# Pool-queue wait placement around the indirect gathers and scatters of the expert-tile combine stage

A Trainium2 kernel in raw Bass, reviewed for correctness before it was run.

## The reference

~~~python
import numpy as np
import jax
import jax.numpy as jnp
def _softmax(x, axis=-1):
    return jax.nn.softmax(x, axis=axis)
def _gelu(x):
    return jax.nn.gelu(x, approximate=True)
def _silu(x):
    return jax.nn.silu(x)
def _sigmoid(x):
    return jax.nn.sigmoid(x)
def _layernorm(x, axis=-1, eps=1e-05):
    m = jnp.mean(x, axis=axis, keepdims=True)
    v = jnp.var(x, axis=axis, keepdims=True)
    return (x - m) / jnp.sqrt(v + eps)
def _scatter_add(tgt, idx, src, axis=0):
    return tgt.at[idx].add(src)
def _segment_sum(src, seg, n):
    return jax.ops.segment_sum(src, seg, n)
kernel_name = 'mk_xattn_ffn_d1_seqx_r4_a5bc08'
def setup_inputs(seed: int=0):
    np.random.seed(seed)
    _w = jnp.asarray
    def _rec_inputs():
        import jax
        import jax.numpy as jnp
        _rk = jax.random.key(seed)
        x = -0.000917 + 0.9994 * jax.random.normal(jax.random.fold_in(_rk, 1), (8, 256, 256), jnp.float32)
        _lenS = 256 - jax.random.randint(jax.random.fold_in(_rk, 7), (8,), 0, max(1, 256 // 4) + 1, jnp.int32)
        _lenS2 = 77 - jax.random.randint(jax.random.fold_in(_rk, 8), (8,), 0, max(1, 77 // 4) + 1, jnp.int32)
        _ctx_1024P = jax.random.normal(jax.random.fold_in(_rk, 11), (8, 16, 256), jnp.float32)
        _ctx_1024c = jax.random.dirichlet(jax.random.fold_in(_rk, 511), 0.3 * jnp.ones((16,), jnp.float32), (8, 77))
        _ctx_1024t = jnp.einsum('bsk,bkd->bsd', _ctx_1024c, _ctx_1024P)
        _ctx_1024t = _ctx_1024t * jax.lax.rsqrt(jnp.mean(jnp.square(_ctx_1024t)) + 1e-12) * 0.953939
        ctx_1024 = 0.000579855 + 1.00008 * (_ctx_1024t + 0.3 * jax.random.normal(jax.random.fold_in(_rk, 611), (8, 77, 256), jnp.float32))
        _validS = jnp.arange(256)[None, :] < _lenS[:, None]
        _validS2 = jnp.arange(77)[None, :] < _lenS2[:, None]
        _causal = jnp.tril(jnp.ones((256, 256), dtype=bool))
        mask_Bx1xSxS2_ik1 = jnp.where(jnp.broadcast_to(_validS2[:, None, None, :], (8, 1, 256, 77)), 1, 0).astype(jnp.int32)
        return (x, ctx_1024, mask_Bx1xSxS2_ik1)
    x, ctx_1024, mask_Bx1xSxS2_ik1 = _rec_inputs()
    def _L0_xattn_setup():
        import jax, jax.numpy as jnp
        import numpy as np
        B, S, D, H = (2, 512, 256, 16)
        HD = D // H
        SCALE = HD ** (-0.5)
        key = jax.random.key(seed)
        ks = jax.random.split(key, 12)
        def lin(kw, kb):
            w = jax.random.normal(kw, (D, D), jnp.float32) * D ** (-0.5)
            b = jax.random.normal(kb, (D,), jnp.float32) * 0.01
            return (w, b)
        Wq, bq = lin(ks[0], ks[1])
        Wk, bk = lin(ks[2], ks[3])
        Wv, bv = lin(ks[4], ks[5])
        Wo, bo = lin(ks[6], ks[7])
        q = jax.random.normal(ks[8], (B, S, D), jnp.float32)
        k = jax.random.normal(ks[9], (B, S, D), jnp.float32)
        v = jax.random.normal(ks[10], (B, S, D), jnp.float32)
        mask = jax.random.randint(ks[11], (B, 1, S, S), 0, 2, jnp.int32)
        return {'q': q, 'k': k, 'v': v, 'mask': mask, 'Wq': Wq, 'bq': bq, 'Wk': Wk, 'bk': bk, 'Wv': Wv, 'bv': bv, 'Wo': Wo, 'bo': bo}
    _L0_xattn_all = _L0_xattn_setup()
    _L0_xattn_in = {k: v for k, v in _L0_xattn_all.items() if k in ('Wq', 'bq', 'Wk', 'bk', 'Wv', 'bv', 'Wo', 'bo')}
    del _L0_xattn_all
    def _L0_ffn_setup():
        import jax, jax.numpy as jnp
        import numpy as np
        E = 16
        H = 256
        F = 512
        TOP_K = 1
        B, S = (2, 256)
        key = jax.random.key(seed)
        ks = jax.random.split(key, 7)
        s = 0.02
        return {'hidden_states': jax.random.normal(ks[0], (B, S, H), jnp.float32), 'w_router': jax.random.normal(ks[1], (E, H), jnp.float32) * s, 'gate_up_proj': jax.random.normal(ks[2], (E, H, 2 * F), jnp.float32) * s, 'down_proj': jax.random.normal(ks[3], (E, F, H), jnp.float32) * s, 'w_gate': jax.random.normal(ks[4], (F, H), jnp.float32) * s, 'w_up': jax.random.normal(ks[5], (F, H), jnp.float32) * s, 'w_down': jax.random.normal(ks[6], (H, F), jnp.float32) * s}
    _L0_ffn_all = _L0_ffn_setup()
    _L0_ffn_in = {k: v for k, v in _L0_ffn_all.items() if k in ('w_router', 'gate_up_proj', 'down_proj', 'w_gate', 'w_up', 'w_down')}
    del _L0_ffn_all
    return {'x': x, 'ctx_1024': ctx_1024, 'mask_Bx1xSxS2_ik1': mask_Bx1xSxS2_ik1, 'L0_xattn_Wq': _L0_xattn_in['Wq'], 'L0_xattn_bq': _L0_xattn_in['bq'], 'L0_xattn_Wk': _L0_xattn_in['Wk'], 'L0_xattn_bk': _L0_xattn_in['bk'], 'L0_xattn_Wv': _L0_xattn_in['Wv'], 'L0_xattn_bv': _L0_xattn_in['bv'], 'L0_xattn_Wo': _L0_xattn_in['Wo'], 'L0_xattn_bo': _L0_xattn_in['bo'], 'L0_ffn_w_router': _L0_ffn_in['w_router'], 'L0_ffn_gate_up_proj': _L0_ffn_in['gate_up_proj'], 'L0_ffn_down_proj': _L0_ffn_in['down_proj'], 'L0_ffn_w_gate': _L0_ffn_in['w_gate'], 'L0_ffn_w_up': _L0_ffn_in['w_up'], 'L0_ffn_w_down': _L0_ffn_in['w_down']}
def reference(x, ctx_1024, mask_Bx1xSxS2_ik1, L0_xattn_Wq, L0_xattn_bq, L0_xattn_Wk, L0_xattn_bk, L0_xattn_Wv, L0_xattn_bv, L0_xattn_Wo, L0_xattn_bo, L0_ffn_w_router, L0_ffn_gate_up_proj, L0_ffn_down_proj, L0_ffn_w_gate, L0_ffn_w_up, L0_ffn_w_down):
    import jax
    import jax.numpy as jnp
    def _L0_xattn_ref(q, k, v, mask, Wq, bq, Wk, bk, Wv, bv, Wo, bo):
        import jax, jax.numpy as jnp
        import numpy as np
        B, S, D, H = (2, 512, 256, 16)
        HD = D // H
        SCALE = HD ** (-0.5)
        b = q.shape[0]
        def proj(x, W, bias):
            y = x @ W.T + bias
            return y.reshape(b, -1, H, HD).transpose(0, 2, 1, 3)
        qh, kh, vh = (proj(q, Wq, bq), proj(k, Wk, bk), proj(v, Wv, bv))
        scores = jnp.einsum('bhqd,bhkd->bhqk', qh, kh) * SCALE
        scores = jnp.where(mask == 0, jnp.float32(-1000000000.0), scores)
        attn = jax.nn.softmax(scores, axis=-1)
        out = jnp.einsum('bhqk,bhkd->bhqd', attn, vh)
        out = out.transpose(0, 2, 1, 3).reshape(b, -1, H * HD)
        return out @ Wo.T + bo
    def _L0_ffn_ref(hidden_states, w_router, gate_up_proj, down_proj, w_gate, w_up, w_down):
        import jax, jax.numpy as jnp
        import numpy as np
        E = 16
        H = 256
        F = 512
        TOP_K = 1
        B, S = (2, 256)
        b, s, h = hidden_states.shape
        x = hidden_states.reshape(-1, h)
        logits = x @ w_router.T
        _, top_idx = jax.lax.top_k(logits, TOP_K)
        mask = jax.nn.one_hot(top_idx, E, dtype=logits.dtype).sum(axis=1)
        scores = jax.nn.sigmoid(logits) * mask
        masked_inputs = scores.T[:, :, None] * x[None, :, :]
        gate_up = jnp.einsum('eth,ehf->etf', masked_inputs, gate_up_proj)
        gate, up = jnp.split(gate_up, 2, axis=-1)
        expert_out = jnp.einsum('etf,efh->eth', up * jax.nn.silu(gate), down_proj)
        shared = jax.nn.silu(x @ w_gate.T) * (x @ w_up.T) @ w_down.T
        out = shared + expert_out.sum(axis=0)
        return out.reshape(b, s, h)
    x = x + _L0_xattn_ref(_layernorm(x, axis=-1), ctx_1024, ctx_1024, mask_Bx1xSxS2_ik1, L0_xattn_Wq, L0_xattn_bq, L0_xattn_Wk, L0_xattn_bk, L0_xattn_Wv, L0_xattn_bv, L0_xattn_Wo, L0_xattn_bo)
    x = x + _L0_ffn_ref(_layernorm(x, axis=-1), L0_ffn_w_router, L0_ffn_gate_up_proj, L0_ffn_down_proj, L0_ffn_w_gate, L0_ffn_w_up, L0_ffn_w_down)
    return x
_drawn_inputs = setup_inputs
def setup_inputs(seed=0):
    import zlib
    import numpy as np
    out = dict(_drawn_inputs(seed))
    spreads = {}
    factors = {'L0_xattn_bq': 8.0,
     'L0_xattn_bk': 8.0,
     'L0_xattn_bv': 5.759,
     'L0_xattn_bo': 6.361,
     'L0_ffn_w_router': 6.727,
     'L0_ffn_gate_up_proj': 6.474,
     'L0_ffn_down_proj': 6.462,
     'L0_ffn_w_gate': 2.747,
     'L0_ffn_w_up': 2.697,
     'L0_ffn_w_down': 2.694}
    for name, (base, spread) in spreads.items():
        noise = np.random.default_rng([zlib.crc32(name.encode()), seed]).standard_normal(out[name].shape)
        drawn = base * np.exp(spread * noise) if base else spread * noise
        out[name] = jnp.asarray(drawn.astype(out[name].dtype))
    for name, factor in factors.items():
        out[name] = (out[name] * factor).astype(out[name].dtype)
    return out
~~~

## The kernel before

This version passed the check below.

Parts that the change does not touch are left out, as marked.

~~~python
from contextlib import ExitStack
import concourse.bass as bass
from concourse import mybir
F32 = mybir.dt.float32
F16 = mybir.dt.float16
BF16 = mybir.dt.bfloat16
I32 = mybir.dt.int32
ALU = mybir.AluOpType
ACT = mybir.ActivationFunctionType
AX_X = mybir.AxisListType.X
P = 128
EPS = 1e-5
MASKED = -1000000000.0
VISIBLE = 3e38
T_LAG = 3
V_LAG = 4
NBUF = 4
def xattn_moe(nc, x, ctxT, mask, wqkvoT, qkbias, vobias, wrT, wguT, wdT, wexp, out):
    B, S, D = x.shape
    K = ctxT.shape[3]
    DC = D // P
    QT = S // P
    T = B * S
    NTT = T // P
    H = 16
    HD = D // H
    HC = H // DC
    HU = HC // 2
    VP = 3
    VW = VP * HD + 1
    SCALE = HD ** -0.5
    E = wrT.shape[2]
    FF = wdT.shape[1] * P
    FC = FF // P
    NT = NTT + E - 1
    UB = QT * H // HU
    UT = UB // QT
    assert UB == 8 and DC == 2 and QT == 2 and E == 16 and NTT == 16 and FC == 4 and B == 8
    ctx = ExitStack()
    with ctx:
        def sb(name, shape, dt=F32):
            return ctx.enter_context(nc.sbuf_tensor(name, shape, dt))
        def sem(name):
            return ctx.enter_context(nc.semaphore(name))
        slots_in = nc.dram_tensor("slots_in", [NT * P, D + 1], F32, kind="Internal").ap()
        base = nc.dram_tensor("base", [T, D], F32, kind="Internal").ap()
        ps = ctx.enter_context(nc.psum_tensor("ps", [P, 8, 512], F32))
        bank_s, bank_pt, bank_o, bank_m = (0, 1), (2, 3), (4, 5), (6, 7)
        bank_g, bank_u, bank_d, bank_x = (0, 1), (2, 3), (4, 5), (6, 7)
        bank_cnt, bank_l = 4, 5
        ident = sb("ident", [P, P])
        ones = sb("ones", [P, P])
        before = sb("before", [P, P])
        headblk = sb("headblk", [P, HC])
        neghalf = sb("neghalf", [P, QT])
        ident16 = sb("ident16", [P, P], F16)
        carrier = sb("carrier", [1, 1])
        no_token = sb("no_token", [P, D + 1])
        rank_rev = sb("rank_rev", [P, E])
        tile_lo = sb("tile_lo", [P, NTT])
        tile_no = sb("tile_no", [1, NT])
        w_qkvo = sb("w_qkvo", [P, 4, DC, D])
        b_qk = sb("b_qk", [P, 2, DC])
        bq_scaled = sb("bq_scaled", [P, DC])
        b_vo = sb("b_vo", [P, 2, D])
        w_r = sb("w_r", [P, DC, E])
        w_gu = sb("w_gu", [P, DC, 2 * FF])
        w_d = sb("w_d", [P, FC, D])
        x_in = [sb(f"x_in{s}", [P, QT, D]) for s in range(2)]
        ctx_in = [sb(f"ctx_in{s}", [P, DC, K]) for s in range(2)]
        mask_in = [sb(f"mask_in{s}", [P, QT, K], I32) for s in range(2)]
        cap = [sb(f"cap{s}", [P, QT, K]) for s in range(2)]
        seen = sb("seen", [P, QT, K])
        bn6 = sb("bn6", [P, QT, 6])
        mv = sb("mv", [P, QT, 2])
        var_eps = sb("var_eps", [P, QT])
        rstd = sb("rstd", [P, QT])
        xn = sb("xn", [P, QT, D])
        xnT = sb("xnT", [P, DC, S])
        qT = [sb(f"qT{s}", [P, DC, S]) for s in range(2)]
        kT = sb("kT", [P, DC, K])
        kblk = [sb(f"kblk{s}", [P, DC, HC, K]) for s in range(2)]
        val = sb("val", [K, D])
        val_left = [sb(f"val_left{i}", [K, D]) for i in range(VP - 2)]
        vals = [sb(f"vals{s}", [K, H, VW], BF16) for s in range(2)]
        prob = [sb(f"prob{s}", [P, HU, K]) for s in range(4)]
        prob_hi = [sb(f"prob_hi{s}", [P, HU, K], F16) for s in range(4)]
        prob_lo = [sb(f"prob_lo{s}", [P, HU, K], F16) for s in range(4)]
        top = [sb(f"top{s}", [P, HU]) for s in range(4)]
        probT = [sb(f"probT{s}", [K, 2, HU, P], F16) for s in range(2)]
        rden = [sb(f"rden{s}", [P, HC]) for s in range(2)]
        att_sum = [sb(f"att_sum{s}", [P, HC, HD]) for s in range(2)]
        att = sb("att", [P, QT, D])
        attT = sb("attT", [P, DC, S])
        x1 = sb("x1", [P, NTT, D])
        bn6b = sb("bn6b", [P, QT, 6])
        mvb = sb("mvb", [P, QT, 2])
        var_eps2 = sb("var_eps2", [P, QT])
        rstd2 = sb("rstd2", [P, QT])
        xn2 = sb("xn2", [P, NTT, D + 1])
        xn2T = sb("xn2T", [P, DC, T])
        logits = sb("logits", [P, NTT, E])
        top_l = sb("top_l", [P, NTT])
        pick = sb("pick", [P, NTT, E])
        top_w = sb("top_w", [P, NTT])
        onehot = sb("onehot", [P, NTT, E])
        eneg = sb("eneg", [P, NTT])
        eneg1 = sb("eneg1", [P, NTT])
        score = sb("score", [P, NTT])
        tot = sb("tot", [P, E, NTT])
        upto = sb("upto", [P, E, NTT])
        prev = sb("prev", [P, E, NTT])
        n_e = sb("n_e", [P, E])
        over = sb("over", [P, E, NTT])
        tiles_e = sb("tiles_e", [P, E])
        upto_e = sb("upto_e", [P, E])
        prev_e = sb("prev_e", [P, E])
        adj = sb("adj", [P, E])
        off = sb("off", [P, NTT, E])
        slot_f = sb("slot_f", [P, NTT])
        slot = sb("slot", [P, NTT], I32)
        le = sb("le", [1, NT, E])
        tile_e_f = sb("tile_e_f", [1, NT])
        tile_w = sb("tile_w", [1, NT], I32)
        act_g = [sb(f"act_g{s}", [P, 512]) for s in range(2)]
        hT = [sb(f"hT{s}", [P, FC, S]) for s in range(2)]
        w_e = [sb(f"w_e{s}", [P, DC * 2 * FF + FC * D]) for s in range(NBUF)]
        xs = [sb(f"xs{s}", [P, D + 1]) for s in range(NBUF)]
        token = [sb(f"token{s}", [P, 1], I32) for s in range(NBUF)]
        xb = [sb(f"xb{s}", [P, D]) for s in range(2)]
        xsT = [sb(f"xsT{s}", [P, DC, P]) for s in range(2)]
        ys = [sb(f"ys{s}", [P, D]) for s in range(2)]
        w_attn_in, w_attn_rest_in, w_ffn_in = sem("w_attn_in"), sem("w_attn_rest_in"), sem("w_ffn_in")
        in_ready = [sem(f"in_ready{s}") for s in range(2)]
        const_base, const_ready, bq_ready, const_dve = sem("const_base"), sem("const_ready"), sem("bq_ready"), sem("const_dve")
        ln_step, ve_ready, rstd_ready, xn_ready = sem("ln_step"), sem("ve_ready"), sem("rstd_ready"), sem("xn_ready")
        xres_ready, seen_ready, cap_ready = sem("xres_ready"), sem("seen_ready"), sem("cap_ready")
        hi_ready, lo_ready, val_ready, val_step, vals_ready, att_summed = (sem(n) for n in (
            "hi_ready", "lo_ready", "val_ready", "val_step", "vals_ready", "att_summed"))
        kv_psum, kv_out, kblk_ready = sem("kv_psum"), sem("kv_out"), sem("kblk_ready")
        xnT_psum, xnT_out, q_psum, q_out = sem("xnT_psum"), sem("xnT_out"), sem("q_psum"), sem("q_out")
        s_psum, s_masked, s_top, s_shifted = sem("s_psum"), sem("s_masked"), sem("s_top"), sem("s_shifted")
        exp_done, pt_psum, pt_out, pv_done = sem("exp_done"), sem("pt_psum"), sem("pt_out"), sem("pv_done")
        rden_ready, att_ready = sem("rden_ready"), sem("att_ready")
        attT_psum, attT_out, y_psum, x1_added = sem("attT_psum"), sem("attT_out"), sem("y_psum"), sem("x1_added")
        ln2_step, ve2_ready, rstd2_ready, xn2_ready = sem("ln2_step"), sem("ve2_ready"), sem("rstd2_ready"), sem("xn2_ready")
        xn2T_psum, xn2T_out, l_psum = sem("xn2T_psum"), sem("xn2T_out"), sem("l_psum")
        route_step, top_ready, eneg_ready, onehot_ready = sem("route_step"), sem("top_ready"), sem("eneg_ready"), sem("onehot_ready")
        xs_ready, cnt_psum, slot_ready, tile_e_ready = sem("xs_ready"), sem("cnt_psum"), sem("slot_ready"), sem("tile_e_ready")
        zero_ready, slots_zeroed, scattered = sem("zero_ready"), sem("slots_zeroed"), sem("scattered")
        gu_psum, silu_done, h_ready, d_psum, shared_added = sem("gu_psum"), sem("silu_done"), sem("h_ready"), sem("d_psum"), sem("shared_added")
        we_in = [sem(f"we_in{s}") for s in range(NBUF)]
        xs_in = [sem(f"xs_in{s}") for s in range(NBUF)]
        xsT_psum, xsT_out, egu_psum, esilu_done = sem("xsT_psum"), sem("xsT_out"), sem("egu_psum"), sem("esilu_done")
        eh_ready, ed_psum, ys_ready = sem("eh_ready"), sem("ed_psum"), sem("ys_ready")
        ys_out = [sem(f"ys_out{s}") for s in range(2)]
        xb_in = [sem(f"xb_in{s}") for s in range(2)]
        token_ready, base_stored, xb_init = sem("token_ready"), sem("base_stored"), sem("xb_init")
        block = ctx.enter_context(nc.Block())
        def batches(eng, body):
            body(0, 0, 0)
            body(0, 1, 1)
            with eng.Fori(1, B // 2 - 1) as i:
                body(i, 0, None)
                body(i, 1, None)
            body(B // 2 - 1, 0, B - 2)
            body(B // 2 - 1, 1, B - 1)
        def unit_at(q, s, k):
            if k >= 0:
                return q, s, k
            return (q, 0, k + UB) if s else (q - 1, 1, k + UB)
        def slot_tiles(eng, body):
            for j in range(NBUF):
                body(0, j, j)
            with eng.Fori(1, NT // NBUF) as i:
                for r in range(NBUF):
                    body(i, r, None)
            for j in range(NBUF * (NT // NBUF), NT):
                body(j // NBUF, j % NBUF, j)
        @block.sync
        def _(sp):
            def load_batch(b):
                s = b % 2
# ... lines 184 to 222 left out
            for g in range(B - 2):
                store_base(g)
            sp.wait_ge(scattered, 16 * NTT)
            for j in range(NBUF):
                load_rows(j, j)
            for g in range(B - 2, B):
                store_base(g)
            full = (NT - NBUF) // NBUF
            with sp.Fori(0, full) as i:
                for s in range(NBUF):
                    load_tile(NBUF * i + (NBUF + s), s)
            for s in range((NT - NBUF) % NBUF):
                load_tile(NBUF * (full + 1) + s, s)
        @block.gpsimd
        def _(pool):
            pool.memset(no_token[:, 0:D], 0.0).then_inc(zero_ready, 1)
            pool.iota(no_token[:, D:D + 1], pattern=[[0, 1]], base=T, channel_multiplier=1,
                      allow_small_or_imprecise_dtypes=True).then_inc(zero_ready, 1)
            pool.iota(xn2[:, :, D], pattern=[[P, NTT]], base=0, channel_multiplier=1,
                      allow_small_or_imprecise_dtypes=True).then_inc(zero_ready, 1)
            pool.memset(ident[:, :], 0.0).then_inc(const_base, 1)
            pool.memset(ones[:, :], 1.0).then_inc(const_base, 1)
            pool.memset(neghalf[:, :], -0.5).then_inc(const_ready, 1)
            pool.wait_ge(const_base, 2)
            pool.affine_select(out=ident[:, :], in_=ident[:, :], compare_op=ALU.not_equal, fill=1.0,
                               base=0, pattern=[[-1, P]], channel_multiplier=1).then_inc(const_ready, 1)
            pool.affine_select(out=before[:, :], in_=ones[:, :], compare_op=ALU.is_gt, fill=0.0,
                               base=0, pattern=[[1, P]], channel_multiplier=-1).then_inc(const_ready, 1)
            pool.affine_select(out=headblk[:, :], in_=ones[:, 0:HC], compare_op=ALU.is_ge, fill=0.0,
                               base=0, pattern=[[-HD, HC]], channel_multiplier=1).then_inc(const_base, 1)
            pool.wait_ge(const_base, 3)
            pool.affine_select(out=headblk[:, :], in_=headblk[:, :], compare_op=ALU.is_gt, fill=0.0,
                               base=HD, pattern=[[HD, HC]], channel_multiplier=-1).then_inc(const_ready, 1)
            pool.iota(rank_rev[:, :], pattern=[[-1, E]], base=E, channel_multiplier=0,
                      allow_small_or_imprecise_dtypes=True).then_inc(const_ready, 1)
            pool.iota(tile_lo[:, :], pattern=[[P, NTT]], base=0, channel_multiplier=0,
                      allow_small_or_imprecise_dtypes=True).then_inc(const_ready, 1)
            pool.iota(tile_no[:, :], pattern=[[1, NT]], base=0, channel_multiplier=0,
                      allow_small_or_imprecise_dtypes=True).then_inc(const_ready, 1)
            for s in range(2):
                pool.memset(vals[s][:, :, VP * HD:VW], 1.0).then_inc(const_ready, 1)
            pool.wait_ge(zero_ready, 3)
            pool.wait_ge(const_ready, 9)
            pool.tensor_copy(ident16[:, :], ident[:, :]).then_inc(const_ready, 1)
            pool.wait_ge(w_attn_in, 48)
            pool.wait_ge(const_ready, 10)
            pool.tensor_scalar(bq_scaled[:, :], b_qk[:, 0, :], SCALE, None, ALU.mult).then_inc(bq_ready, 1)
            def rstd_first(q, s):
                pool.wait_ge(ve_ready, 2 * q + (s + 1))
                pool.tensor_tensor(rstd[:, :], var_eps[:, :], neghalf[:, 0:QT], ALU.pow).then_inc(rstd_ready, 1)
            def rstd_second(q, s):
                pool.wait_ge(ve2_ready, 2 * q + (s + 1))
                pool.tensor_tensor(rstd2[:, :], var_eps2[:, :], neghalf[:, 0:QT], ALU.pow).then_inc(rstd2_ready, 1)
            def keep_residual(q, s):
                b = 2 * q + s
                pool.tensor_tensor(x1[:, bass.ds(QT * b, QT), :], x_in[s][:, :, :],
                                   b_vo[:, 1:2, :].to_broadcast([P, QT, D]), ALU.add).then_inc(xres_ready, 1)
            def spread_keys(q, s, c):
                b = 2 * q + s
                if c == 0:
                    pool.wait_ge(kv_out, DC * (b + 1))
                pool.tensor_tensor(kblk[s][:, c], kT[:, c:c + 1, :].to_broadcast([P, HC, K]),
                                   headblk[:, :].rearrange("p (h o) -> p h o", o=1).to_broadcast([P, HC, K]),
                                   ALU.mult).then_inc(kblk_ready, 1)
            def split_values(q, s, n, step):
                b = 2 * q + s
                part = lambda i: vals[s][:, :, i * HD:(i + 1) * HD]
                left = [val, *val_left]
                heads = lambda a: a[:, :].rearrange("k (h d) -> k h d", h=H)
                if step == 0:
                    pool.wait_ge(val_ready, b + 1)
                    if n not in (0, 1):
                        pool.wait_ge(pv_done, UB * (b - 1))
                    pool.tensor_tensor(part(0), heads(left[0]), heads(no_token[0:K, 0:D]), ALU.add).then_inc(val_step, 1)
                    pool.wait_ge(val_step, 3 * b + 1)
                    pool.tensor_tensor(heads(left[1]), heads(left[0]), part(0), ALU.subtract).then_inc(val_step, 1)
                else:
                    pool.wait_ge(val_step, 3 * b + 2)
                    pool.tensor_tensor(part(1), heads(left[1]), heads(no_token[0:K, 0:D]), ALU.add).then_inc(val_step, 1)
                    pool.wait_ge(val_step, 3 * b + 3)
                    pool.tensor_tensor(part(2), heads(left[1]), part(1), ALU.subtract).then_inc(vals_ready, 1)
            def shift(q, s, k):
                pool.wait_ge(s_top, UB * (2 * q + s) + (k + 1))
                pool.tensor_tensor(prob[k % 4][:, :, :], prob[k % 4][:, :, :],
                                   top[k % 4][:, :].rearrange("p (h o) -> p h o", o=1).to_broadcast([P, HU, K]),
                                   ALU.subtract).then_inc(s_shifted, 1)
            def low_part(q, s, k):
                pool.wait_ge(hi_ready, UB * (2 * q + s) + (k + 1))
                pool.tensor_tensor(prob_lo[k % 4][:, :, :], prob[k % 4][:, :, :], prob_hi[k % 4][:, :, :],
                                   ALU.subtract).then_inc(lo_ready, 1)
            def batch(q, s, n):
                nq, ns = (q + 1, 0) if s else (q, 1)
                for k in range(UB):
                    if k == 0 and n != B - 1:
                        rstd_first(nq, ns)
                    if k == 2 and n not in (0, 1):
                        rstd_second(q - 1, s)
                    shift(q, s, k)
                    if k >= 1 or n != 0:
                        low_part(*unit_at(q, s, k - 1))
                    if n == B - 1:
                        continue
                    if k in (2, 3):
                        spread_keys(nq, ns, k - 2)
                    if k == 4:
                        keep_residual(nq, ns)
                    if k in (5, 6):
                        split_values(nq, ns, None if n is None else n + 1, k - 5)
            rstd_first(0, 0)
            for c in range(DC):
                spread_keys(0, 0, c)
            keep_residual(0, 0)
            split_values(0, 0, 0, 0)
            split_values(0, 0, 0, 1)
            batches(pool, batch)
            low_part(B // 2 - 1, 1, UB - 1)
            rstd_second(B // 2 - 1, 0)
            rstd_second(B // 2 - 1, 1)
            pool.wait_ge(slot_ready, 1)
            pool.wait_ge(slots_zeroed, 16)
            pool.wait_ge(xs_ready, NTT)
            for t in range(NTT):
                pool.indirect_dma_start(slots_in, bass.IndirectOffsetOnAxis(ap=slot[:, t:t + 1], axis=0),
                                        xn2[:, t, :], None).then_inc(scattered, 16)
            tokens = out.rearrange("b s d -> (b s) d")
            def gather_base(j, s):
                pool.wait_ge(token_ready, j + 1)
                pool.wait_ge(base_stored, 16 * B)
                pool.indirect_dma_start(xb[s % 2][:, :], None, base, bass.IndirectOffsetOnAxis(ap=token[s][:, 0:1], axis=0),
                                        bounds_check=T - 1, oob_is_err=False).then_inc(xb_in[s % 2], 16)
            def combine(q, s, j):
                if j is None or j < NT - 1:
                    gather_base(NBUF * q + (s + 1), (s + 1) % NBUF)
                pool.wait_ge(ys_ready, NBUF * q + (s + 1))
                pool.wait_ge(const_ready, 10)
                pool.indirect_dma_start(tokens, bass.IndirectOffsetOnAxis(ap=token[s][:, 0:1], axis=0), ys[s % 2][:, :], None,
                                        bounds_check=T - 1, oob_is_err=False).then_inc(ys_out[s % 2], 16)
            for s in range(2):
                pool.memset(xb[s][:, :], 0.0).then_inc(xb_init, 1)
            pool.wait_ge(xb_init, 2)
            gather_base(0, 0)
            slot_tiles(pool, combine)
            pool.wait_ge(ys_out[0], 16 * ((NT + 1) // 2))
            pool.wait_ge(ys_out[1], 16 * (NT // 2))
        @block.tensor
        def _(pe):
            def project_kv(q, s):
                for c in range(DC):
                    for k in range(DC):
                        pe.matmul(ps[:, bank_m[0], c * K:(c + 1) * K], w_qkvo[:, 1, k, c * P:(c + 1) * P],
                                  ctx_in[s][:, k, :], start=(k == 0), stop=(k == DC - 1))
                for k in range(DC):
                    mm = pe.matmul(ps[0:K, bank_m[0], 2 * K:2 * K + D], ctx_in[s][:, k, :], w_qkvo[:, 2, k, :],
                                   start=(k == 0), stop=(k == DC - 1))
                mm.then_inc(kv_psum, 1)
            def transpose_xn(q, s):
                b = 2 * q + s
                pe.wait_ge(xn_ready, 2 * (b + 1))
                for c in range(DC):
                    for t in range(QT):
                        mm = pe.transpose(ps[:, bank_m[1], c * S + t * P:c * S + (t + 1) * P],
                                          xn[:, t, c * P:(c + 1) * P], ident[:, :])
                mm.then_inc(xnT_psum, 1)
            def project_q(q, s):
                b = 2 * q + s
                pe.wait_ge(val_ready, b + 1)
                pe.wait_ge(xnT_out, b + 1)
                for c in range(DC):
                    for k in range(DC):
                        mm = pe.matmul(ps[:, bank_m[0], c * S:(c + 1) * S], w_qkvo[:, 0, k, c * P:(c + 1) * P],
                                       xnT[:, k, :], start=(k == 0), stop=(k == DC - 1))
                mm.then_inc(q_psum, 1)
            def scores(q, s, k, started):
                b = 2 * q + s
                u = UB * b + k
                t, c, g = k // UT, (k // 2) % DC, k % 2
                if k == 0:
                    pe.wait_ge(q_out, DC * (b + 1))
                    pe.wait_ge(kblk_ready, DC * (b + 1))
                if started:
                    pe.wait_ge(s_masked, u - 1)
                pe.matmul(ps[:, bank_s[k % 2], 0:HU * K], qT[s][:, c, t * P:(t + 1) * P],
                          kblk[s][:, c, g * HU:(g + 1) * HU, :].rearrange("p h k -> p (h k)"),
                          start=True, stop=True).then_inc(s_psum, 1)
            def transpose_prob(q, s, k, started):
                u = UB * (2 * q + s) + k
                pe.wait_ge(lo_ready, u + 1)
                if started:
                    pe.wait_ge(pt_out, u - 1)
                bank = ps[0:K, bank_pt[k % 2], :].bitcast(F16)
                for i, part in enumerate((prob_hi, prob_lo)):
                    for h in range(HU):
                        mm = pe.transpose(bank[:, (i * HU + h) * P:(i * HU + h + 1) * P], part[k % 4][:, h, :], ident16[:, :])
                mm.then_inc(pt_psum, 1)
            def attend(q, s, k, started):
                b = 2 * q + s
                u = UB * b + k
                c, g = (k // 2) % DC, k % 2
                pe.wait_ge(pt_out, u + 1)
                if k == 0:
                    pe.wait_ge(vals_ready, b + 1)
                if g == 0 and started:
                    pe.wait_ge(att_ready, UB // 2 * b + (k // 2 - 1))
                for h in range(HU):
                    o = ps[:, bank_o[c], (g * HU + h) * VW:(g * HU + h + 1) * VW]
                    v = vals[s][:, c * HC + g * HU + h, :]
                    pe.matmul(o, probT[k % 2][:, 0, h, :], v, start=True, stop=False)
                    mm = pe.matmul(o, probT[k % 2][:, 1, h, :], v, start=False, stop=True)
                mm.then_inc(pv_done, 1)
            def transpose_att(q, s):
                b = 2 * q + s
                pe.wait_ge(att_ready, UB // 2 * (b + 1))
                for c in range(DC):
                    for t in range(QT):
                        mm = pe.transpose(ps[:, bank_m[1], c * S + t * P:c * S + (t + 1) * P],
                                          att[:, t, c * P:(c + 1) * P], ident[:, :])
                mm.then_inc(attT_psum, 1)
            def project_out(q, s):
                b = 2 * q + s
                pe.wait_ge(attT_out, b + 1)
                for t in range(QT):
                    for k in range(DC):
                        mm = pe.matmul(ps[:, bank_m[1], t * D:(t + 1) * D], attT[:, k, t * P:(t + 1) * P], w_qkvo[:, 3, k, :],
                                       start=(k == 0), stop=(k == DC - 1))
                mm.then_inc(y_psum, 1)
            def batch(q, s, n):
                b = 2 * q + s
                nq, ns = (q + 1, 0) if s else (q, 1)
                pq, pp = (q, 0) if s else (q - 1, 1)
                last = n == B - 1
                for k in range(UB):
                    if k < UB - 1:
                        scores(q, s, k + 1, n != 0 or k >= 1)
                    elif not last:
                        scores(nq, ns, 0, True)
                    if k >= T_LAG or n != 0:
                        transpose_prob(*unit_at(q, s, k - T_LAG), n != 0 or k >= T_LAG + 2)
                    if k >= V_LAG or n != 0:
                        attend(*unit_at(q, s, k - V_LAG), n != 0 or k >= V_LAG + 4)
                    if k == 0 and not last:
                        pe.wait_ge(in_ready[ns], 48 * (nq + 1))
                        pe.wait_ge(q_out, DC * (b + 1))
                        project_kv(nq, ns)
                    if k == 2 and not last:
                        if n not in (0, 1):
                            pe.wait_ge(x1_added, b - 1)
                        transpose_xn(nq, ns)
                    if k == 3 and not last:
                        project_q(nq, ns)
                    if k == 5 and n != 0:
                        if last:
                            pe.wait_ge(x1_added, b - 1)
                        else:
                            pe.wait_ge(xnT_out, b + 2)
                        transpose_att(pq, pp)
                    if k == 7 and n != 0:
                        project_out(pq, pp)
            pe.wait_ge(w_attn_in, 48)
            pe.wait_ge(in_ready[0], 48)
            project_kv(0, 0)
            pe.wait_ge(const_ready, 10)
            transpose_xn(0, 0)
            project_q(0, 0)
# ... lines 486 to 699 left out
        def _(dve):
            def apart():
                dve.memset(carrier[:, :], 0.0)
            def ln1_stats(q, s):
# ... lines 704 to 707 left out
                dve.wait_ge(ln_step, 4 * b + 2)
                apart()
                for t in range(QT):
                    dve.bn_aggr(mv[:, t, :], bn6[:, t, :]).then_inc(ln_step, 1)
                dve.wait_ge(ln_step, 4 * b + 4)
                dve.tensor_scalar(var_eps[:, :], mv[:, :, 1], EPS, None, ALU.add).then_inc(ve_ready, 1)
            def ln1_apply(q, s, started):
                b = 2 * q + s
# ... lines 716 to 721 left out
            def read_mask(q, s):
                b = 2 * q + s
                dve.tensor_scalar(seen[:, :, :], mask_in[s][:, :, :], 0.0, VISIBLE, ALU.not_equal, ALU.mult).then_inc(seen_ready, 1)
                dve.wait_ge(seen_ready, b + 1)
                dve.tensor_scalar(cap[s][:, :, :], seen[:, :, :], MASKED, None, ALU.add).then_inc(cap_ready, 1)
            def read_kv(q, s, started):
                b = 2 * q + s
# ... lines 729 to 732 left out
                for c in range(DC):
                    dve.tensor_scalar(kT[:, c, :], ps[:, bank_m[0], c * K:(c + 1) * K], b_qk[:, 1, c:c + 1], None,
                                      ALU.add).then_inc(kv_out, 1)
                dve.tensor_tensor(val[:, :], ps[0:K, bank_m[0], 2 * K:2 * K + D], b_vo[0:K, 0, :], ALU.add).then_inc(val_ready, 1)
            def mask_scores(q, s, k, started):
                b = 2 * q + s
# ... lines 739 to 756 left out
            def normalise(q, s, m, started=True):
# ... lines 758 to 764 left out
                dve.tensor_reduce(att_sum[m % 2][:, :, :], o[:, :, 0:VP * HD].rearrange("p h (i d) -> p h d i", i=VP),
                                  AX_X, ALU.add).then_inc(att_summed, 1)
                dve.wait_ge(rden_ready, n + 1)
                dve.wait_ge(att_summed, n + 1)
# ... lines 769 to 773 left out
            def add_attention(q, s):
# ... lines 775 to 777 left out
                here = x1[:, bass.ds(QT * b, QT), :]
                dve.tensor_tensor(here, ps[:, bank_m[1], :].rearrange("p (t d) -> p t d", t=QT), here, ALU.add).then_inc(x1_added, 1)
                dve.wait_ge(x1_added, b + 1)
                apart()
                for t in range(QT):
                    dve.bn_stats(bn6b[:, t, :], x1[:, bass.ds(QT * b + t, 1), :].rearrange("p o d -> p (o d)")).then_inc(ln2_step, 1)
                dve.wait_ge(ln2_step, 4 * b + 2)
                apart()
                for t in range(QT):
                    dve.bn_aggr(mvb[:, t, :], bn6b[:, t, :]).then_inc(ln2_step, 1)
                dve.wait_ge(ln2_step, 4 * b + 4)
                dve.tensor_scalar(var_eps2[:, :], mvb[:, :, 1], EPS, None, ALU.add).then_inc(ve2_ready, 1)
            def ln2_apply(q, s):
                b = 2 * q + s
# ... lines 792 to 819 left out
            dve.wait_ge(w_attn_in, 48)
            dve.wait_ge(const_ready, 10)
            ln1_stats(0, 0)
            read_mask(0, 0)
# ... lines 824 to 852 left out
            dve.wait_ge(eneg_ready, 1)
            step(dve.tensor_scalar(eneg1[:, :], eneg[:, :], 1.0, None, ALU.add))
            step(dve.reciprocal(score[:, :], eneg1[:, :]))
            dve.wait_ge(xn2T_psum, B)
# ... lines 857 to 863 left out
            def add_shared(g, s):
                dve.wait_ge(d_psum, g + 1)
                here = x1[:, bass.ds(QT * g, QT), :]
                dve.tensor_tensor(here, ps[:, bank_d[s], :].rearrange("p (t d) -> p t d", t=QT), here, ALU.add).then_inc(shared_added, 1)
            hidden_out(0, 0, 0)
            hidden_out(0, 1, 0)
# ... lines 870 to 873 left out
            step(dve.tensor_copy(tot[:, :, :], all_))
            step(dve.tensor_tensor_scan(flat(upto), ones[:, 0:1].to_broadcast([P, E * NTT]), flat(tot), 0.0, ALU.mult, ALU.add))
            step(dve.tensor_tensor(prev[:, :, :], upto[:, :, :], tot[:, :, :], ALU.subtract))
            step(dve.tensor_reduce(n_e[:, :], tot[:, :, :], AX_X, ALU.add))
            step(dve.tensor_tensor(over[:, :, :], n_e[:, :].rearrange("p (e o) -> p e o", o=1).to_broadcast([P, E, NTT]),
                                   tile_lo[:, :].rearrange("p (o t) -> p o t", o=1).to_broadcast([P, E, NTT]), ALU.is_gt))
            step(dve.tensor_reduce(tiles_e[:, :], over[:, :, :], AX_X, ALU.add))
            step(dve.tensor_tensor_scan(upto_e[:, :], ones[:, 0:E], tiles_e[:, :], 0.0, ALU.mult, ALU.add))
            step(dve.tensor_tensor(le[:, :, :], upto_e[0:1, :].rearrange("p (o e) -> p o e", o=1).to_broadcast([1, NT, E]),
                                   tile_no[:, :].rearrange("p (j o) -> p j o", o=1).to_broadcast([1, NT, E]), ALU.is_le))
            step(dve.tensor_reduce(tile_e_f[:, :], le[:, :, :], AX_X, ALU.add))
            dve.tensor_scalar(tile_w[:, :], tile_e_f[:, :], float(E - 1), float(P * wexp.shape[2]), ALU.min, ALU.mult).then_inc(tile_e_ready, 1)
            step(dve.tensor_tensor(prev_e[:, :], upto_e[:, :], tiles_e[:, :], ALU.subtract))
            step(dve.scalar_tensor_tensor(adj[:, :], prev_e[:, :], float(P), prev[:, :, 0], ALU.mult, ALU.subtract))
            step(dve.tensor_tensor(off[:, :, :], cnt, prev[:, :, :].rearrange("p e t -> p t e"), ALU.add))
            step(dve.tensor_tensor(pick[:, :, :], off[:, :, :], over_t(adj[:, :]), ALU.add))
            step(dve.tensor_tensor(off[:, :, :], pick[:, :, :], onehot[:, :, :], ALU.mult))
            step(dve.tensor_reduce(slot_f[:, :], off[:, :, :], AX_X, ALU.add))
            dve.tensor_copy(slot[:, :], slot_f[:, :]).then_inc(slot_ready, 1)
            hidden_out(1, 0, 1)
# ... lines 894 to 907 left out
            def expert_rows(j, s, stored):
# ... lines 909 to 912 left out
                else:
                    dve.wait_ge(xb_in[s % 2], 16)
                dve.tensor_tensor(ys[s % 2][:, :], ps[:, bank_d[s % 2], 0:D], xb[s % 2][:, :], ALU.add).then_inc(ys_ready, 1)
            expert_hidden(0, 0, True)
            expert_hidden(1, 1, True)
# ... lines 918 to 926 left out
_OUT = ((8, 256, 256), "float32")
# ... lines 928 to 931 left out
def kernel(x, ctx_1024, mask_Bx1xSxS2_ik1, L0_xattn_Wq, L0_xattn_bq, L0_xattn_Wk, L0_xattn_bk, L0_xattn_Wv,
# ... lines 933 to 956 left out
    for name, v in arrays.items():
        v = arrays[name] = np.ascontiguousarray(v)
        args.append(nc.dram_tensor(name, v.shape, mybir.dt.from_np(v.dtype), kind="ExternalInput").ap())
    args.append(nc.dram_tensor("out", _OUT[0], mybir.dt.from_np(np.dtype(_OUT[1])), kind="ExternalOutput").ap())
# ... lines 961 to 964 left out
~~~

## The change

The expert phase has the Pool queue gather base rows and scatter finished rows once per slot tile, each time after a wait whose value depends on the loop counter. The change gives those waits a small Pool instruction to ride on: `apart()` adds two known constants into a one-element scratch tile `pool_carrier`. This follows the pattern the Vector queue already uses with `carrier`. It also replaces the always-satisfied `pool.wait_ge(const_ready, 10)` that stood between the `ys_ready` wait and the scatter.

~~~diff
--- before.py
+++ after.py
@@ -54,8 +54,9 @@
         headblk = sb("headblk", [P, HC])
         neghalf = sb("neghalf", [P, QT])
         ident16 = sb("ident16", [P, P], F16)
         carrier = sb("carrier", [1, 1])
+        pool_carrier = sb("pool_carrier", [1, 1])
         no_token = sb("no_token", [P, D + 1])
         rank_rev = sb("rank_rev", [P, E])
         tile_lo = sb("tile_lo", [P, NTT])
         tile_no = sb("tile_no", [1, NT])
@@ -344,18 +345,21 @@
             for t in range(NTT):
                 pool.indirect_dma_start(slots_in, bass.IndirectOffsetOnAxis(ap=slot[:, t:t + 1], axis=0),
                                         xn2[:, t, :], None).then_inc(scattered, 16)
             tokens = out.rearrange("b s d -> (b s) d")
+            def apart():
+                pool.tensor_tensor(pool_carrier[:, :], neghalf[0:1, 0:1], neghalf[0:1, 0:1], ALU.add)
             def gather_base(j, s):
                 pool.wait_ge(token_ready, j + 1)
+                apart()
                 pool.wait_ge(base_stored, 16 * B)
                 pool.indirect_dma_start(xb[s % 2][:, :], None, base, bass.IndirectOffsetOnAxis(ap=token[s][:, 0:1], axis=0),
                                         bounds_check=T - 1, oob_is_err=False).then_inc(xb_in[s % 2], 16)
             def combine(q, s, j):
                 if j is None or j < NT - 1:
                     gather_base(NBUF * q + (s + 1), (s + 1) % NBUF)
                 pool.wait_ge(ys_ready, NBUF * q + (s + 1))
-                pool.wait_ge(const_ready, 10)
+                apart()
                 pool.indirect_dma_start(tokens, bass.IndirectOffsetOnAxis(ap=token[s][:, 0:1], axis=0), ys[s % 2][:, :], None,
                                         bounds_check=T - 1, oob_is_err=False).then_inc(ys_out[s % 2], 16)
             for s in range(2):
                 pool.memset(xb[s][:, :], 0.0).then_inc(xb_init, 1)
~~~

## The check

The check is the build for the chip, then a run in the instruction-level simulator with its race detector on. The run must end, and the outputs must be finite and agree with the reference within bounds. The ways it can end:

A. it passes
B. a data race: two accesses to the same memory (SBUF, PSUM or DRAM) that nothing orders, a PSUM bank conflict among them
C. a semaphore race: a wait that different increments can meet, or an increment or clear that is not ordered with a wait and can change what the wait sees
D. deadlock or hang: instructions wait on each other for ever, whether the build finds the cycle, the simulator stops, or the run times out
E. NaN or inf turns up in an output or on the way
F. wrong values: finite, but they differ from the reference by more than the check allows
G. a read of memory that was never written or still holds another tile's data, or an access out of bounds
H. the build refuses the kernel: no space, an operand or instruction that the hardware rules do not allow, or a check of the builder such as low-precision accumulation
I. the chip stops the program with an error

## The review, before the run

**Scratch tile `pool_carrier` (least trusted).** Only Pool writes it and nobody reads it. With NT = 31 there are 31 calls of `gather_base` (one before the loop, 30 from `combine`) and 31 scatters, so `apart()` runs 62 times on the same four bytes with no `then_inc`.

Two neighbouring writes in `combine(j)` are ordered only by Pool program order. The second carries `ys_ready >= j+1`. That comes from the add of tile j, which needs gather j, issued one `combine` earlier, so it does not prove that the first `apart()` finished.

A detector that demands a semaphore between any two same-engine writes would object here. Vector's `carrier` is weak evidence, since its visible writes have self-waits between them.

In favour of safety, both writes are on partition 0 and therefore on one Q7 core. The Trainium skill's "GPSIMD Engine Reference" places the Pool hazard where a different core wrote the partitions. There is also no read that could see an old value.

**Does the wait still hold the DMA?** Before, `ys_ready` was followed by a second wait and then the scatter. Now the wait precedes `apart()`, and the scatter follows in the same queue. Pool DMAs have their descriptors generated on the Q7 cores, so the scatter should not overtake an earlier Pool engine instruction that is still waiting. If the model let a Pool DMA pass a blocked engine instruction, the `token` and `ys` reads would race. This is a smaller doubt.

**Source `neghalf`.** It is written once by `pool.memset(neghalf[:, :], -0.5).then_inc(const_ready, 1)`. The other `const_ready` increments before the first wait are ident, before, headblk, rank_rev, tile_lo, tile_no and two vals memsets, nine in all. `pool.wait_ge(const_ready, 9)` needs every one of them, so the operand is initialised and ordered. The result is -1, finite and unused.

**The removed wait.** Pool already passed `pool.wait_ge(const_ready, 10)` before `bq_scaled`, and nothing clears the semaphore. Dropping the later copy loses no ordering.

**`token` and `base`.** The gather still follows `token_ready >= j+1` and `base_stored >= 16*B` = 128. Only the instruction carrying the first wait differs.

**`xb` reuse.** Gather j+1 overwrites `xb[(j+1)%2]`, last read by the add of tile j-1. `combine(j-1)` waited for `ys_ready >= j`, which that add raises. The wait now sits on an earlier Pool instruction, and the order is kept.

**`ys` and `token` reuse.** `ys_out` and `xb_in` keep the same increments per DMA. The final waits are 16*16 = 256 and 16*15 = 240, matching 16 even and 15 odd tiles.

**Loop trips.** `slot_tiles` covers j = 0..3, then q = 1..6 with four bodies (4..27), then 28..30. The loop's last gather is tile 28. The tail gathers 29 and 30, and j = 30 gathers nothing. This is unchanged.

**Deadlock.** `apart()` adds no semaphore and no new dependency. Gather j+1 still goes out before Pool blocks on `ys_ready` for tile j, so the add always finds its rows.

**Build rules.** Pool `tensor_tensor` with a loop-valued wait already occurs in `rstd_first` and `shift`. A one-partition `[1, 1]` fp32 add starts at partition 0, with both inputs in the same quadrant. There is no PSUM operand.

**Space.** The listed SBUF tensors sum to about 209.5 kB per partition against roughly 208 KiB (212,992 bytes) usable. Even with each tile padded to 32 bytes the total is near 210.6 kB, so one more small tile fits. Later addresses move, but by whole words.

**Numerics.** No output path uses the new value. Gather, expert add and scatter compute what they did before.

The WAW on `pool_carrier` is the only new unsignalled conflict. It is same-engine, same-partition and never read.

Chances: A 77%, B 13%, C 1%, D 2%, E 0.5%, F 1%, G 1.5%, H 3.5%, I 0.5%.

Forecast: A.

## The result

The version failed with a data race.

~~~text
RaceCondition: Single-core race (core 0)
WRITE(pool_carrier) without proper synchronization with prior op WRITE(pool_carrier) which is Pool instruction #241, but this WRITE is only synchronized with Pool instructions through #240.
Prior Instruction I-821 :  PL TensorTensor wait:S[token_ready]>=1 out=[dt.float32@pool_carrier_set:[[1, 1], [1, 1]]] in=[dt.float32@neghalf_set:[[2, 1], [1, 1]], dt.float32@neghalf_set:[[2, 1], [1, 1]]] op=AluOpType.add 
Current Instruction I-827 :  PL TensorTensor wait:S[token_ready]>=2 out=[dt.float32@pool_carrier_set:[[1, 1], [1, 1]]] in=[dt.float32@neghalf_set:[[2, 1], [1, 1]], dt.float32@neghalf_set:[[2, 1], [1, 1]]] op=AluOpType.add 
~~~

## The repair

A later version passed the same check. Against the failing version:

~~~diff
--- before.py
+++ after.py
@@ -49,19 +49,19 @@
         bank_g, bank_u, bank_d, bank_x = (0, 1), (2, 3), (4, 5), (6, 7)
         bank_cnt, bank_l = 4, 5
         ident = sb("ident", [P, P])
         ones = sb("ones", [P, P])
         before = sb("before", [P, P])
         headblk = sb("headblk", [P, HC])
         neghalf = sb("neghalf", [P, QT])
         ident16 = sb("ident16", [P, P], F16)
         carrier = sb("carrier", [1, 1])
-        pool_carrier = sb("pool_carrier", [1, 1])
+        pool_carrier = sb("pool_carrier", [1, 2])
         no_token = sb("no_token", [P, D + 1])
         rank_rev = sb("rank_rev", [P, E])
         tile_lo = sb("tile_lo", [P, NTT])
         tile_no = sb("tile_no", [1, NT])
         w_qkvo = sb("w_qkvo", [P, 4, DC, D])
         b_qk = sb("b_qk", [P, 2, DC])
         bq_scaled = sb("bq_scaled", [P, DC])
         b_vo = sb("b_vo", [P, 2, D])
         w_r = sb("w_r", [P, DC, E])
@@ -151,18 +151,19 @@
         zero_ready, slots_zeroed, scattered = sem("zero_ready"), sem("slots_zeroed"), sem("scattered")
         gu_psum, silu_done, h_ready, d_psum, shared_added = sem("gu_psum"), sem("silu_done"), sem("h_ready"), sem("d_psum"), sem("shared_added")
         we_in = [sem(f"we_in{s}") for s in range(NBUF)]
         xs_in = [sem(f"xs_in{s}") for s in range(NBUF)]
         xsT_psum, xsT_out, egu_psum, esilu_done = sem("xsT_psum"), sem("xsT_out"), sem("egu_psum"), sem("esilu_done")
         eh_ready, ed_psum, ys_ready = sem("eh_ready"), sem("ed_psum"), sem("ys_ready")
         ys_out = [sem(f"ys_out{s}") for s in range(2)]
         xb_in = [sem(f"xb_in{s}") for s in range(2)]
         token_ready, base_stored, xb_init = sem("token_ready"), sem("base_stored"), sem("xb_init")
+        parted = [sem(f"parted{i}") for i in range(2)]
         block = ctx.enter_context(nc.Block())
         def batches(eng, body):
             body(0, 0, 0)
             body(0, 1, 1)
             with eng.Fori(1, B // 2 - 1) as i:
                 body(i, 0, None)
                 body(i, 1, None)
             body(B // 2 - 1, 0, B - 2)
             body(B // 2 - 1, 1, B - 1)
@@ -340,31 +341,33 @@
             rstd_second(B // 2 - 1, 0)
             rstd_second(B // 2 - 1, 1)
             pool.wait_ge(slot_ready, 1)
             pool.wait_ge(slots_zeroed, 16)
             pool.wait_ge(xs_ready, NTT)
             for t in range(NTT):
                 pool.indirect_dma_start(slots_in, bass.IndirectOffsetOnAxis(ap=slot[:, t:t + 1], axis=0),
                                         xn2[:, t, :], None).then_inc(scattered, 16)
             tokens = out.rearrange("b s d -> (b s) d")
-            def apart():
-                pool.tensor_tensor(pool_carrier[:, :], neghalf[0:1, 0:1], neghalf[0:1, 0:1], ALU.add)
+            def apart(i, j):
+                if not isinstance(j, int) or j > 0:
+                    pool.wait_ge(parted[i], j)
+                pool.tensor_tensor(pool_carrier[:, i:i + 1], neghalf[0:1, 0:1], neghalf[0:1, 0:1], ALU.add).then_inc(parted[i], 1)
             def gather_base(j, s):
                 pool.wait_ge(token_ready, j + 1)
-                apart()
+                apart(0, j)
                 pool.wait_ge(base_stored, 16 * B)
                 pool.indirect_dma_start(xb[s % 2][:, :], None, base, bass.IndirectOffsetOnAxis(ap=token[s][:, 0:1], axis=0),
                                         bounds_check=T - 1, oob_is_err=False).then_inc(xb_in[s % 2], 16)
             def combine(q, s, j):
                 if j is None or j < NT - 1:
                     gather_base(NBUF * q + (s + 1), (s + 1) % NBUF)
                 pool.wait_ge(ys_ready, NBUF * q + (s + 1))
-                apart()
+                apart(1, NBUF * q + s)
                 pool.indirect_dma_start(tokens, bass.IndirectOffsetOnAxis(ap=token[s][:, 0:1], axis=0), ys[s % 2][:, :], None,
                                         bounds_check=T - 1, oob_is_err=False).then_inc(ys_out[s % 2], 16)
             for s in range(2):
                 pool.memset(xb[s][:, :], 0.0).then_inc(xb_init, 1)
             pool.wait_ge(xb_init, 2)
             gather_base(0, 0)
             slot_tiles(pool, combine)
             pool.wait_ge(ys_out[0], 16 * ((NT + 1) // 2))
             pool.wait_ge(ys_out[1], 16 * (NT // 2))
~~~

## Which parts matter

Each of these was run through the same check:

- only the part of the repair at lines 58 to 58 (from `pool_carrier = sb("pool_carrier", [1, 1])`) of the failing version: was refused by the build ("AssertionError: tensor_tensor free size mismatch: AP[0] has 2 elements per partition, AP[1] has 1 elements per partition /   line 237, in xattn_moe: @block.gpsimd /   line 367, in _: gather_base(0, 0)")
- only the part of the repair at lines 160 to 160 (from `block = ctx.enter_context(nc.Block())`) of the failing version: failed with a data race, as before
- the repair without its part at lines 58 to 58 (from `pool_carrier = sb("pool_carrier", [1, 1])`) of the failing version: was refused by the build ("IndexError: slice (Some(1), Some(2), None) for dimension 1 is out of range [0, 1] for [1, 1] /   line 371, in _: slot_tiles(pool, combine) /   line 176, in slot_tiles: body(0, j, j)")
- the repair without its part at lines 349 to 353 (from `def apart():`) of the failing version: was refused by the build ("AssertionError: tensor_tensor free size mismatch: AP[0] has 2 elements per partition, AP[1] has 1 elements per partition /   line 238, in xattn_moe: @block.gpsimd /   line 368, in _: gather_base(0, 0)")

## Why

**The fault.** The change adds a Pool instruction that writes one fixed cell and signals nothing:

`pool.tensor_tensor(pool_carrier[:, :], neghalf[0:1, 0:1], neghalf[0:1, 0:1], ALU.add)`

`gather_base` and `combine` both call it, so the same four bytes are rewritten throughout the combine phase. No semaphore records that any of these writes has finished.

**How the message arises.** `gather_base(j, s)` waits for `token_ready` at `j + 1`.

- I-821 waits for `token_ready>=1`, so it is the write of `gather_base(0, 0)`.
- I-827 waits for `token_ready>=2`, so it is the write of `gather_base(1, 1)`, the first thing `combine` does for tile 0.

Between the two, in code order, stand only `pool.wait_ge(base_stored, 16 * B)`, the first gather DMA and the second `token_ready` wait. Neither wait is on anything that the first write raises, because that write has no `then_inc`.

The last Pool engine instructions that signal and are waited for are the two `xb` memsets, through `pool.wait_ge(xb_init, 2)`. The first `apart()` is the next engine instruction after them. This fits "only synchronized with Pool instructions through #240" with the earlier write at #241. The tool does not name #240, so that identification is an inference. The detector did not accept program order on the Pool queue as order between these two writes.

After the memsets, no Pool engine instruction in this phase signals at all. The self-synchronised point therefore has nothing further to advance on, apart from DMA completions. Whether a DMA completion would count for an earlier engine write is not settled, since the run stops at the first pair.

**The repair.** The rewritten `apart(i, j)` ends in `.then_inc(parted[i], 1)`, and for every `j` but the static 0 it first does `pool.wait_ge(parted[i], j)`. Before call j on a cell there have been exactly j increments, from calls 0 to j-1, so the wait covers every earlier write of that cell. This is real ordering, not a silenced check. Each stream makes 31 calls, and the loop trips pass `NBUF * q + (s + 1)` for the gathers (after call 0 before the loop) and `NBUF * q + s` for the scatters, which matches the count.

The gather and scatter streams interleave, and each waits only for its own semaphore. On one shared cell, a gather write against a scatter write would still lack an edge. Giving each stream its own column of `pool_carrier` removes that pair.

**What the partial runs show.**

- Declaring `parted` alone fails with the same data race, so the declaration cures nothing by itself.
- Widening the tile alone is refused: the old `apart()` writes two elements from one-element inputs.
- The repair without the widening is refused by an out-of-range slice.
- The repair without the new `apart` is refused by the same size mismatch.

Three of these four never reached the detector. The runs show that the parts depend on one another. They do not show that two cells are needed for the race as such; that rests on reading the code.

A single cell with one semaphore counted over the interleaved sequence, or a fresh cell for each call, might also do (both not run).

**Unrelated.** The removed `pool.wait_ge(const_ready, 10)` plays no part: the repair does not restore it, and it could not have ordered writes to `pool_carrier`. `neghalf` is in the message only as the input of both instructions, and `token_ready` only as their wait; `xb`, `ys` and `base` are not in it.

## On a chip

Probably only the checker objects. Both writes are on partition 0, and by the Trainium skill's GPSIMD Engine Reference a Q7 core starts its next instruction after finishing its own share of the last, so one core should make these writes in order. By the code every write also stores the same value and nothing reads the cell; no run on a chip is shown.

## The review in hindsight

The review found the cause and chose another letter. It wrote that `apart()` runs "62 times on the same four bytes with no `then_inc`", that "A detector that demands a semaphore between any two same-engine writes would object here", and gave B 13%.

The step that went wrong is "In favour of safety, both writes are on partition 0 and therefore on one Q7 core", followed by "There is also no read that could see an old value". That argues about harm on the chip, while the check includes a race detector. It was assumed without support that the detector excuses a write-after-write on one queue when nobody reads the cell.

The code leaned the other way. Every other engine instruction in the Pool block carries a `then_inc`, and Pool waits on itself before rewriting `headblk` (`pool.wait_ge(const_base, 3)`). The review also noted that Vector's `carrier` writes "have self-waits between them": in `add_attention` a `ln2_step` wait on later Vector instructions stands between two `apart()` calls. That left the new code with no passing example, in the printed Pool and Vector code, of a rewrite with no wait before it that covers the earlier write.

It examined the two writes inside one `combine`. The reported pair comes earlier, gather 0 against gather 1, with the same cause.

## What to carry to other kernels

When a change adds a dummy or scratch instruction that runs more than once, treat its output as a real buffer: this detector reported two Pool writes to the same bytes with no completion wait between them, even though nothing reads the value. Look for a semaphore raised by the first write, or, as with Vector's `carrier`, by a later compute instruction of the same engine, and waited for before the second. If two interleaved streams each count their own semaphore, check that they do not also share a cell.
